# A change to a kernel

A Trainium2 kernel in Tile for eight cores. Each change is traced through the code before it is run; then its result is given, and at the end why.

## The inputs

From the reference program:

~~~python
kernel_name = 'mk_seq_preln_d1_jaxref_r4_9e9750'
~~~

The reference program's inputs, by name, type and shape, before any split over the cores:

~~~text
L0_attn_X: bfloat16 [2, 2048, 256]
L0_attn_Wq: bfloat16 [256, 256]
L0_attn_Wv: bfloat16 [256, 256]
L0_attn_q_norm_w: bfloat16 [16, 16]
L0_attn_v_norm_w: bfloat16 [16, 16]
L0_ffn_Wg: bfloat16 [256, 32]
L0_ffn_W1: bfloat16 [32, 256, 128]
L0_ffn_W2: bfloat16 [32, 128, 256]
L0_ffn_W3: bfloat16 [32, 256, 128]
L0_ffn_Ws1: bfloat16 [256, 256]
L0_ffn_Ws2: bfloat16 [256, 256]
L0_ffn_Ws3: bfloat16 [256, 256]
~~~

## The kernel

This version passes the check below.

~~~python
import contextlib
import numpy as np
import ml_dtypes
import concourse.bass as bass
import concourse.tile as tile
from concourse import mybir
from concourse.libnrt import PhysicalAddress, get_dma_mask_from_physical, logical_to_physical_core_id
F32 = mybir.dt.float32
BF = mybir.dt.bfloat16
ACTF = mybir.ActivationFunctionType
ALU = mybir.AluOpType
AX = mybir.AxisListType
GROUPS = [list(range(8))]
E = 32
CAP = 2048.0
CJ = 32
def input_shard_spec():
    return {"L0_attn_X": ("core_a", ("core_b", "hbm"), None)}
def _consts():
    p = np.arange(128)
    ident = np.eye(128)
    causal = (p[:, None] <= p[None, :]).astype(np.float64)
    strict = (p[:, None] < p[None, :]).astype(np.float64)
    bd = (p[:, None] // 16 == p[None, :] // 16).astype(np.float64)
    ones = np.ones((128, 128))
    even = ((p // 16) % 2 == 0).astype(np.float64)[:, None]
    hsel = np.zeros((128, 32))
    hsel[p, p // 16] = 1.0
    hsel[p, 16 + 8 + p // 16] = 1.0
    a = np.concatenate([ident, bd, hsel, even, 1 - even], axis=1)
    b = np.concatenate([causal, strict, ones], axis=1)
    cm = np.zeros((8, 128, 16), np.float32)
    for me in range(8):
        for r in range(8):
            cm[me, :, r] = float(r < me and r // 4 == me // 4)
            cm[me, :, 8 + r] = float(r < me)
    return a.astype(ml_dtypes.bfloat16), b.astype(ml_dtypes.bfloat16), cm.reshape(8 * 128, 16)
def MASK(src, dst):
    return get_dma_mask_from_physical(src, dst)
def kernel(tc: tile.TileContext, ins: dict, outs: list) -> None:
    nc = tc.nc
    x_in = ins["L0_attn_X"]
    out_rows = outs[0][:, :, :].rearrange("b l d -> (b l) d")
    ca_np, cb_np, cm_np = _consts()
    ca_d = nc.inline_tensor(ca_np, name="ca_d")
    cb_d = nc.inline_tensor(cb_np, name="cb_d")
    cm_d = nc.inline_tensor(cm_np, name="cm_d")
    PE, ACT, DVE, POOL, SP = (mybir.EngineType.PE, mybir.EngineType.Activation, mybir.EngineType.DVE,
                              mybir.EngineType.Pool, mybir.EngineType.SP)
    with contextlib.ExitStack() as st:
        big = st.enter_context(tc.sbuf_pool(name="big", bufs=1))
        wk = st.enter_context(tc.sbuf_pool(name="wk", bufs=3))
        ps = st.enter_context(tc.psum_pool(name="ps", bufs=4))
        def pw(shape, dt=F32):
            return ps.tile(shape, dt, name="w", tag="w", bufs=4)
        def pyt(shape, dt=F32):
            return ps.tile(shape, dt, name="y", tag="y", bufs=2)
        nc.scalar.preload_act_table_set("natural_log_exp_and_others")
        x = big.tile([128, 4, 256], BF, name="x")
        xr = x_in[0, :, :].rearrange("(t p) d -> p t d", p=128)
        for h in range(2):
            nc.sync.dma_start(out=x[:, 2 * h:2 * h + 2, :], in_=xr[:, 2 * h:2 * h + 2, :])
        ca = big.tile([128, ca_np.shape[1]], BF, name="ca")
        cb = big.tile([128, cb_np.shape[1]], BF, name="cb")
        wq = big.tile([128, 2, 256], BF, name="wq")
        wv = big.tile([128, 2, 256], BF, name="wv")
        qwc = big.tile([128, 2], BF, name="qwc")
        vwb = big.tile([128, 256], BF, name="vwb")
        cm = big.tile([128, 16], F32, name="cm")
        wg = big.tile([128, 2, E], BF, name="wg")
        ws1 = big.tile([128, 2, 256], BF, name="ws1")
        ws3 = big.tile([128, 2, 256], BF, name="ws3")
        ws2 = big.tile([128, 2, 256], BF, name="ws2")
        nc.scalar.dma_start(out=ca[:], in_=ca_d[:, :])
        nc.sync.dma_start(out=wv[:], in_=ins["L0_attn_Wv"][:, :].rearrange("(c p) d -> p c d", p=128))
        nc.scalar.dma_start(out=vwb[:], in_=ins["L0_attn_v_norm_w"][:, :].flatten().partition_broadcast(128))
        nc.scalar.dma_start(out=qwc[:], in_=ins["L0_attn_q_norm_w"][:, :].flatten().rearrange("(c p) -> p c", p=128))
        nc.sync.dma_start(out=wq[:], in_=ins["L0_attn_Wq"][:, :].rearrange("(c p) d -> p c d", p=128))
        pid = nc.sync.partition_id()
        nc.sync.dma_start(out=cm[:], in_=cm_d[bass.ds(pid * 128, 128), :])
        NU = 4
        wts = [big.tile([128, 3, 8, 256], BF, name=f"wts{u}") for u in range(NU)]
        def load_weights(u, k):
            es = slice(8 * u, 8 * u + 8)
            if k < 2:
                nc.sync.dma_start(out=wts[u][:, k, :, :].rearrange("p e (c h) -> p e c h", c=2),
                                  in_=ins["L0_ffn_W" + "13"[k]][es, :, :].rearrange("e (p c) h -> p e c h", c=2))
            else:
                nc.sync.dma_start(out=wts[u][:, 2, :, :], in_=ins["L0_ffn_W2"][es, :, :].rearrange("e p d -> p e d"))
        wload = [(u, k) for u in range(NU) for k in range(3)]
        EARLY = 4
        for (u, k) in wload[:EARLY]:
            load_weights(u, k)
            if (u, k) == (0, 0):
                nc.sync.dma_start(out=cb[:], in_=cb_d[:, :])
        def load_rest():
            nc.sync.dma_start(out=wg[:], in_=ins["L0_ffn_Wg"][:, :].rearrange("(p c) e -> p c e", c=2))
            nc.sync.dma_start(out=ws1[:], in_=ins["L0_ffn_Ws1"][:, :].rearrange("(p c) h -> p c h", c=2))
            nc.sync.dma_start(out=ws3[:], in_=ins["L0_ffn_Ws3"][:, :].rearrange("(p c) h -> p c h", c=2))
            nc.sync.dma_start(out=ws2[:], in_=ins["L0_ffn_Ws2"][:, :].rearrange("(c p) d -> p c d", p=128))
            for (u, k) in wload[EARLY:]:
                load_weights(u, k)
        ident = ca[:, 0:128]
        bd = ca[:, 128:256]
        hsel = [ca[:, 256 + 16 * c:272 + 16 * c] for c in range(2)]
        even = ca[:, 288:289]
        odd = ca[:, 289:290]
        causal = cb[:, 0:128]
        strict = cb[:, 128:256]
        ones = cb[:, 256:384]
        st.enter_context(tc.manual_schedule(engines={PE, ACT, DVE, POOL, SP}))
        every = big.tile([128, 8, 32], BF, name="every")
        coll1 = tc.collective(replica_groups=GROUPS, shared_outs=[every[:]], sems=1)
        cc1 = coll1.__enter__()
        zer = big.tile([128, 512], BF, name="zer")
        nc.vector.memset(zer[:], 0.0)
        eps = big.tile([128, 2], F32, name="eps")
        nc.vector.memset(eps[:, 0:1], 1e-5)
        nc.vector.memset(eps[:, 1:2], 1e-8)
        pwm = pw([128, 512])
        for _ in range(9):
            nc.tensor.matmul(pwm[:], lhsT=zer[:, 0:128], rhs=zer[:], start=True, stop=True)
        iota = big.tile([128, 4, CJ, 8], BF, name="iota")
        nc.gpsimd.iota(iota[:], pattern=[[0, 4], [1, CJ], [0, 8]], base=1, channel_multiplier=0,
                       allow_small_or_imprecise_dtypes=True)
        vwq = big.tile([128, 2, 128], BF, name="vwq")
        qeo = big.tile([128, 2, 2], F32, name="qeo")
        cmI = big.tile([128, 8, 128], BF, name="cmI")
        nc.gpsimd.tensor_tensor(out=qeo[:, :, 0], in0=qwc[:], in1=even.to_broadcast([128, 2]), op=ALU.mult)
        nc.gpsimd.tensor_tensor(out=qeo[:, :, 1], in0=qwc[:], in1=odd.to_broadcast([128, 2]), op=ALU.mult)
        stats = big.tile([128, 2, 4, 6], F32, name="stats")
        mv = big.tile([128, 2, 4, 2], F32, name="mv")
        rs = big.tile([128, 2, 4], F32, name="rs")
        nb = big.tile([128, 2, 4], F32, name="nb")
        def ln_stats(i, src, t):
            nc.vector.bn_stats(out=stats[:, i, t, :], in_=src[:, t, :])
            nc.vector.bn_aggr(out=mv[:, i, t, :], in_=stats[:, i, t, :])
        def rsqrt(dst, src, e, scale=1.0):
            nc.scalar.activation(out=dst, in_=src, func=ACTF.Ln, bias=eps[:, e:e + 1], scale=scale)
            nc.scalar.activation(out=dst, in_=dst, func=ACTF.Exp, scale=-0.5)
        def ln_rstd(i, hf):
            hs = slice(2 * hf, 2 * hf + 2)
            rsqrt(rs[:, i, hs], mv[:, i, hs, 1], 0)
        def ln_apply(i, src, dst, t, eng):
            if eng == "v":
                nc.vector.tensor_scalar(out=dst[:, t, :], in0=src[:, t, :], scalar1=mv[:, i, t, 0:1],
                                        scalar2=rs[:, i, t:t + 1], op0=ALU.subtract, op1=ALU.mult)
            else:
                nc.vector.scalar_tensor_tensor(out=nb[:, i, t:t + 1], in0=mv[:, i, t, 0:1], scalar=-1.0,
                                               in1=rs[:, i, t:t + 1], op0=ALU.mult, op1=ALU.mult)
                nc.scalar.activation(out=dst[:, t, :], in_=src[:, t, :], func=ACTF.Identity,
                                     scale=rs[:, i, t:t + 1], bias=nb[:, i, t:t + 1])
        def cp(eng, out, in_):
            if eng == "v":
                return nc.vector.tensor_copy(out=out, in_=in_)
            return nc.scalar.copy(out=out, in_=in_)
        xn = big.tile([128, 4, 256], BF, name="xn")
        wvT = big.tile([128, 2, 256], BF, name="wvT")
        wvs = big.tile([128, 2, 256], BF, name="wvs")
        wqT = big.tile([128, 2, 256], BF, name="wqT")
        xnT = big.tile([128, 2, 512], BF, name="xnT")
        qT = big.tile([128, 2, 512], BF, name="qT")
        sqT = big.tile([128, 2, 512], BF, name="sqT")
        kT = [big.tile([128, 2, 512], BF, name=f"kT{i}") for i in range(2)]
        vn = big.tile([128, 4, 256], BF, name="vn")
        rv = big.tile([128, 2, 32], F32, name="rv")
        rmsq = big.tile([128, 4, 16], F32, name="rmsq")
        rq = big.tile([128, 4, 16], F32, name="rq")
        xr = big.tile([128, 4, 256], BF, name="xr")
        Lb = [None] + [big.tile([128, 2, 128], BF, name=f"Lb{t}") for t in range(1, 4)]
        Sbd = big.tile([128, 2, 128], BF, name="Sbd")
        mine = big.tile([128, 32], BF, name="mine")
        x1 = big.tile([128, 4, 256], F32, name="x1")
        xf = big.tile([128, 4, 256], BF, name="xf")
        xfT = big.tile([128, 2, 512], BF, name="xfT")
        def flip_weight(w, wT):
            pt = pw([128, 2, 256], BF)
            for c in range(2):
                for o in range(2):
                    nc.tensor.transpose(pt[:, c, o * 128:(o + 1) * 128], w[:, o, c * 128:(c + 1) * 128], ident)
            nc.scalar.copy(out=wT[:], in_=pt[:])
        def transposes(src, hf, strided):
            pt = pw([128, 2, 256], BF)
            for c in range(2):
                for tt in range(2):
                    t = 2 * hf + tt
                    sl = src[:, t, c::2] if strided else src[:, t, c * 128:(c + 1) * 128]
                    nc.tensor.transpose(pt[:, c, tt * 128:(tt + 1) * 128], sl, ident)
            return pt
        def projT(wT, hf, alloc):
            p = alloc([128, 2, 256])
            for c in range(2):
                for k in range(2):
                    nc.tensor.matmul(p[:, c, :], lhsT=wT[:, k, c * 128:(c + 1) * 128],
                                     rhs=xnT[:, k, hf * 256:(hf + 1) * 256], start=(k == 0), stop=(k == 1))
            return p
        def pot(shape, dt=F32):
            return ps.tile(shape, dt, name="o", tag="o", bufs=2)
        for t in (0, 1):
            ln_stats(0, x, t)
        ln_rstd(0, 0)
        nc.vector.bn_stats(out=stats[:, 0, 2, :], in_=x[:, 2, :])
        nc.vector.bn_stats(out=stats[:, 0, 3, :], in_=x[:, 3, :])
        ln_apply(0, x, xn, 0, "v")
        ln_apply(0, x, xn, 1, "v")
        for t in (2, 3):
            nc.vector.bn_aggr(out=mv[:, 0, t, :], in_=stats[:, 0, t, :])
        ln_rstd(0, 1)
        flip_weight(wv, wvT)
        nc.gpsimd.tensor_tensor(out=wvs[:], in0=wvT[:], in1=vwb[:].unsqueeze(1).to_broadcast([128, 2, 256]),
                                op=ALU.mult)
        pt = transposes(xn, 0, False)
        cp("v", xnT[:, :, 0:256], pt[:])
        ln_apply(0, x, xn, 2, "v")
        ln_apply(0, x, xn, 3, "v")
        pt = transposes(xn, 1, False)
        cp("v", xnT[:, :, 256:512], pt[:])
        flip_weight(wq, wqT)
        for c in range(2):
            nc.gpsimd.tensor_tensor(out=vwq[:, c, :], in0=bd, in1=qwc[:, c:c + 1].to_broadcast([128, 128]), op=ALU.mult)
        nc.gpsimd.tensor_tensor(out=cmI[:], in0=ident.unsqueeze(1).to_broadcast([128, 8, 128]),
                                in1=cm[:, 0:8].unsqueeze(2).to_broadcast([128, 8, 128]), op=ALU.mult)
        sqv, pv = [], []
        for hf in range(2):
            p = projT(wvT, hf, pw)
            sq = wk.tile([128, 2, 256], BF, name="sq")
            nc.scalar.activation(out=sq[:], in_=p[:], func=ACTF.Square)
            sqv.append(sq)
        for c in range(2):
            for i in range(2):
                nc.vector.tensor_scalar(out=kT[i][:, c, :], in0=xnT[:, c, :], scalar1=qeo[:, c, i:i + 1],
                                        scalar2=None, op0=ALU.mult)
        for hf in range(2):
            p = pw([128, 2, 256])
            for tt in range(2):
                t = 2 * hf + tt
                for c in range(2):
                    nc.tensor.matmul(p[:, tt, :], lhsT=xnT[:, c, t * 128:(t + 1) * 128], rhs=wvs[:, c, :],
                                     start=(c == 0), stop=(c == 1))
            pv.append(p)
            pss = pyt([128, 2, 16])
            for tt in range(2):
                for c in range(2):
                    nc.tensor.matmul(pss[:, tt, :], lhsT=sqv[hf][:, c, tt * 128:(tt + 1) * 128], rhs=hsel[c],
                                     start=(c == 0), stop=(c == 1), skip_group_check=True)
            rsqrt(rv[:, hf, :], pss[:].rearrange("p t h -> p (t h)"), 1, 1.0 / 16)
        pq = [projT(wqT, hf, pot) for hf in range(2)]
        for hf in range(2):
            nc.scalar.copy(out=qT[:, :, hf * 256:(hf + 1) * 256], in_=pq[hf][:])
        for hf in range(2):
            nc.vector.tensor_tensor(
                out=vn[:, 2 * hf:2 * hf + 2, :].rearrange("p t (h d) -> p (t h) d", d=16),
                in0=pv[hf][:].rearrange("p t (h d) -> p (t h) d", d=16),
                in1=rv[:, hf, :].unsqueeze(2).to_broadcast([128, 32, 16]), op=ALU.mult)
        def state(n, alloc):
            pS = alloc([128, 2, 128])
            for t in range(n):
                for c in range(2):
                    nc.tensor.matmul(pS[:, c, :], lhsT=xn[:, t, c * 128:(c + 1) * 128],
                                     rhs=vn[:, t, c * 128:(c + 1) * 128], start=(t == 0 and c == 0),
                                     stop=(t == n - 1), skip_group_check=True)
            return pS
        ats, pas = {}, {}
        KEEP_WARM = ()
        def scores(k):
            score_mm(k)
            raw_mask(k)
        def fill(n):
            pf = pw([128, 512])
            for _ in range(n):
                nc.tensor.matmul(pf[:], lhsT=zer[:, 0:128], rhs=zer[:], start=True, stop=True)
        def score_mm(k):
            tp, kk = divmod(k, 8)
            c, g = divmod(kk, 4)
            pa = pw([128, 4, 128])
            if k in KEEP_WARM:
                nc.tensor.matmul(pa[:], lhsT=zer[:, 0:128], rhs=zer[:], start=True, stop=True, skip_group_check=True)
            for j in range(4):
                t, par = tp * 2 + j // 2, j % 2
                nc.tensor.matmul(pa[:, j, :],
                                 lhsT=kT[par][g * 32:(g + 1) * 32, c, t * 128:(t + 1) * 128],
                                 rhs=qT[g * 32:(g + 1) * 32, c, t * 128:(t + 1) * 128],
                                 start=True, stop=True, skip_group_check=True)
            pas[k] = pa
        def dve_mask(k):
            at = ats[k] = wk.tile([128, 4, 128], BF, name="at", bufs=14)
            nc.vector.tensor_tensor(out=at[:], in0=pas[k][:], in1=causal.unsqueeze(1).to_broadcast([128, 4, 128]),
                                    op=ALU.mult)
        def raw_mask(k):
            at = ats[k] = wk.tile([128, 4, 128], BF, name="at", bufs=14)
            raw = wk.tile([128, 4, 128], BF, name="raw", bufs=6)
            nc.scalar.copy(out=raw[:], in_=pas[k][:])
            nc.gpsimd.affine_select(out=at[:], in_=raw[:], pattern=[[0, 4], [1, 128]], base=0,
                                    channel_multiplier=-1, compare_op=ALU.is_ge, fill=0.0)
        def intra(k):
            tp, kk = divmod(k, 8)
            c, g = divmod(kk, 4)
            for j in range(4):
                t, h = tp * 2 + j // 2, c * 8 + g * 2 + j % 2
                nc.tensor.matmul(po[t][:, h * 16:(h + 1) * 16], lhsT=ats[k][:, j, :],
                                 rhs=vn[:, t, h * 16:(h + 1) * 16], start=False, stop=False, skip_group_check=True)
        def inter(t, S):
            for c in range(2):
                nc.tensor.matmul(po[t][:, c * 128:(c + 1) * 128], lhsT=qT[:, c, t * 128:(t + 1) * 128],
                                 rhs=S[:, c, :], start=False, stop=False, skip_group_check=True)
        def local_state(n):
            pS = state(n, pyt)
            nc.vector.tensor_tensor(out=Lb[n][:], in0=pS[:], in1=vwq[:], op=ALU.mult)
        scores(0)
        scores(1)
        pS = state(4, pw)
        nc.vector.tensor_tensor(out=sqT[:, :, 0:256], in0=qT[:, :, 0:256], in1=qT[:, :, 0:256], op=ALU.mult)
        tot = wk.tile([128, 2, 128], F32, name="tot", bufs=1)
        nc.vector.tensor_tensor(out=tot[:], in0=pS[:], in1=vwq[:], op=ALU.mult)
        with nc.allow_low_precision(reason="one nonzero term per sum"):
            nc.vector.tensor_reduce(out=mine[:].rearrange("p (c d) -> p c d", c=2),
                                    in_=tot[:].rearrange("p c (h d) -> p c d h", d=16), axis=AX.X, op=ALU.add)
        inc = cc1.remote_dma_broadcast_einops(every[:], mine[:], remote_sem=cc1.sems[0], repeat="R p f -> S p R f")
        cc1.wait_inc(cc1.sems[0], inc, acquire=[every[:]])
        coll1.__exit__(None, None, None)
        nc.sync.dma_start(out=wts[1][0:1, 1, 0, 0:1], in_=every[0:1, 0, 0:1])
        load_rest()
        po2 = [pot([128, 2, 256]) for _ in range(2)]
        po = [po2[t // 2][:, t % 2, :] for t in range(4)]
        def clear(i, n=1):
            for _ in range(n):
                nc.tensor.matmul(po2[i][:], lhsT=zer[:, 0:128], rhs=zer[:], start=True, stop=False,
                                 skip_group_check=True)
        def residual(i):
            ts_ = slice(2 * i, 2 * i + 2)
            nc.vector.tensor_tensor(out=xr[:, ts_, :].rearrange("p t (h d) -> p (t h) d", d=16),
                                    in0=x[:, ts_, :].rearrange("p t (h d) -> p (t h) d", d=16),
                                    in1=rmsq[:, ts_, :].rearrange("p t h -> p (t h)").unsqueeze(2)
                                    .to_broadcast([128, 32, 16]), op=ALU.mult)
        def add_residual(i):
            nc.tensor.matmul(po2[i][:], lhsT=ident, rhs=xr[:, 2 * i:2 * i + 2, :], start=False, stop=False,
                             skip_group_check=True)
        def query_scale():
            pss = pyt([128, 4, 16])
            for t in range(4):
                for c in range(2):
                    nc.tensor.matmul(pss[:, t, :], lhsT=sqT[:, c, t * 128:(t + 1) * 128], rhs=hsel[c],
                                     start=(c == 0), stop=(c == 1), skip_group_check=True)
            nc.scalar.activation(out=rq[:], in_=pss[:], func=ACTF.Ln, bias=eps[:, 1:2], scale=1.0 / 16)
            nc.scalar.activation(out=rmsq[:], in_=rq[:], func=ACTF.Exp, scale=0.5)
            nc.scalar.activation(out=rq[:], in_=rq[:], func=ACTF.Exp, scale=-0.5)
        def incoming():
            psin = pyt([128, 32])
            for r in range(8):
                nc.tensor.matmul(psin[:], lhsT=cmI[:, r, :], rhs=every[:, r, :], start=(r == 0), stop=(r == 7))
            nc.vector.tensor_tensor(
                out=Sbd[:].rearrange("p c (h d) -> p c h d", d=16),
                in0=bd.rearrange("p (h d) -> p h d", d=16).unsqueeze(1).to_broadcast([128, 2, 8, 16]),
                in1=psin[:].rearrange("p (c d) -> p c d", c=2).unsqueeze(2).to_broadcast([128, 2, 8, 16]),
                op=ALU.mult)
        def square_q(i):
            sl = slice(i * 256, (i + 1) * 256)
            nc.vector.tensor_tensor(out=sqT[:, :, sl], in0=qT[:, :, sl], in1=qT[:, :, sl], op=ALU.mult)
        scores(2)
        clear(0)
        square_q(1)
        scores(3)
        clear(0)
        scores(4)
        score_mm(5)
        dve_mask(5)
        clear(1, 2)
        scores(6)
        local_state(1)
        query_scale()
        score_mm(7)
        dve_mask(7)
        scores(8)
        scores(9)
        for k in (0, 1, 2, 3, 5):
            intra(k)
        incoming()
        residual(0)
        scores(10)
        score_mm(11)
        scores(12)
        for k in (4, 6, 7):
            intra(k)
        def attend(t):
            if t:
                inter(t, Lb[t])
            inter(t, Sbd)
        def settle(ts_):
            for t in ts_:
                nc.vector.tensor_tensor(out=x1[:, t, :].rearrange("p (h d) -> p h d", d=16),
                                        in0=po[t].rearrange("p (h d) -> p h d", d=16),
                                        in1=rq[:, t, :].unsqueeze(2).to_broadcast([128, 16, 16]), op=ALU.mult)
            for t in ts_:
                nc.vector.bn_stats(out=stats[:, 1, t, :], in_=x1[:, t, :])
            for t in ts_:
                nc.vector.bn_aggr(out=mv[:, 1, t, :], in_=stats[:, 1, t, :])
        wgp = big.tile([128, 2, 4, 8], BF, name="wgp")
        top = big.tile([128, 4, 8], F32, name="top")
        msk = big.tile([128, 4, E], BF, name="msk")
        rm = big.tile([128, 4, E], BF, name="rm")
        G = [big.tile([128, 4, CJ, 8], BF, name=f"G{t}") for t in range(4)]
        xg = [big.tile([128, 2, 2, 4, CJ, 8], BF, name=f"xg{h}") for h in range(2)]
        nmax = big.tile([128, 4], F32, name="nmax")
        sume = big.tile([128, 4], F32, name="sume")
        ex = big.tile([128, 4, E], F32, name="ex")
        hsh = [big.tile([128, 2, 256], BF, name=f"hsh{k}") for k in range(2)]
        plr = [None, None]
        def choose_logits(hf):
            ts_ = (2 * hf, 2 * hf + 1)
            hs = slice(2 * hf, 2 * hf + 2)
            plr[hf] = pyt([128, 2, 2, E])
            lgt, prk = plr[hf][:, 0, :, :], plr[hf][:, 1, :, :]
            for t in ts_:
                for c in range(2):
                    nc.tensor.matmul(lgt[:, t % 2, :], lhsT=xfT[:, c, t * 128:(t + 1) * 128],
                                     rhs=wgp[:, c, :, :].rearrange("p i g -> p (i g)"),
                                     start=(c == 0), stop=(c == 1), skip_group_check=True)
            for t in ts_:
                nc.vector.max(out=top[:, t, :], in_=lgt[:, t % 2, :])
            nc.vector.tensor_tensor(out=msk[:, hs, :], in0=lgt, in1=top[:, hs, 3:4].to_broadcast([128, 2, E]),
                                    op=ALU.is_ge)
        def choose_rank(hf):
            hs = slice(2 * hf, 2 * hf + 2)
            prk = plr[hf][:, 1, :, :]
            nc.tensor.matmul(prk, lhsT=strict, rhs=msk[:, hs, :], start=True, stop=True, skip_group_check=True)
            nc.vector.tensor_scalar(out=nmax[:, hs], in0=top[:, hs, 0], scalar1=-1.0, scalar2=None, op0=ALU.mult)
            nc.vector.scalar_tensor_tensor(out=rm[:, hs, :], in0=prk, scalar=1.0, in1=msk[:, hs, :],
                                           op0=ALU.add, op1=ALU.mult)
        def onehot(t, eng):
            eng.tensor_tensor(
                out=G[t][:], in0=rm[:, t, :].rearrange("p (i g) -> p i g", g=8).unsqueeze(2)
                .to_broadcast([128, 4, CJ, 8]), in1=iota[:], op=ALU.is_equal)
        def exps(hf):
            for t in (2 * hf, 2 * hf + 1):
                nc.scalar.activation(out=ex[:, t, :], in_=plr[hf][:, 0, t % 2, :], func=ACTF.Exp,
                                     bias=nmax[:, t:t + 1], accum_out=sume[:, t:t + 1])
        def gather(t, engs):
            n = 0
            for c in range(2):
                for k in range(2):
                    pg = pw([128, 512])
                    nc.tensor.matmul(pg[:], lhsT=xf[:, t, c::2],
                                     rhs=G[t][:, 2 * k:2 * k + 2, :, :].rearrange("p i j g -> p (i j g)"),
                                     start=True, stop=True, skip_group_check=True)
                    cp(engs[n], xg[t // 2][:, c, t % 2, 2 * k:2 * k + 2, :, :].rearrange("p i j g -> p (i j g)"), pg[:])
                    n += 1
        def shared_in(hf):
            sl = slice(hf * 256, (hf + 1) * 256)
            pg, pu = pw([128, 2, 256]), pw([128, 2, 256])
            for (p_, w_) in ((pg, ws1), (pu, ws3)):
                for k in range(2):
                    for c in range(2):
                        nc.tensor.matmul(p_[:, k, :], lhsT=w_[:, c, k * 128:(k + 1) * 128], rhs=xfT[:, c, sl],
                                         start=(c == 0), stop=(c == 1), skip_group_check=True)
            return pg, pu
        def shared_act(hf, pg, pu):
            s = wk.tile([128, 2, 256], BF, name="s")
            nc.scalar.activation(out=s[:], in_=pg[:], func=ACTF.Silu)
            nc.vector.tensor_tensor(out=hsh[hf][:], in0=s[:], in1=pu[:], op=ALU.mult)
        def shared_out(hf):
            for t in (2 * hf, 2 * hf + 1):
                for k in range(2):
                    nc.tensor.matmul(po[t], lhsT=hsh[hf][:, k, (t % 2) * 128:(t % 2 + 1) * 128], rhs=ws2[:, k, :],
                                     start=False, stop=False, skip_group_check=True)
        nc.gpsimd.tensor_copy(out=wgp[:].rearrange("p c i g -> p c g i"),
                              in_=wg[:].rearrange("p c (g i) -> p c g i", i=4))
        attend(0)
        attend(1)
        add_residual(0)
        scores(13)
        scores(14)
        scores(15)
        dve_mask(11)
        settle((0, 1))
        local_state(2)
        local_state(3)
        residual(1)
        ln_rstd(1, 0)
        ln_apply(1, x1, xf, 1, "a")
        ln_apply(1, x1, xf, 0, "v")
        for k in range(8, 14):
            intra(k)
        add_residual(1)
        attend(2)
        intra(14)
        intra(15)
        attend(3)
        pt0 = transposes(xf, 0, True)
        cp("a", xfT[:, :, 0:256], pt0[:])
        settle((2, 3))
        choose_logits(0)
        ln_rstd(1, 1)
        ln_apply(1, x1, xf, 3, "a")
        ln_apply(1, x1, xf, 2, "v")
        fill(2)
        choose_rank(0)
        onehot(0, nc.vector)
        pt1 = transposes(xf, 1, True)
        cp("a", xfT[:, :, 256:512], pt1[:])
        fill(2)
        choose_logits(1)
        gather(0, "aaaa")
        choose_rank(1)
        onehot(1, nc.vector)
        exps(0)
        exps(1)
        gather(1, "aava")
        onehot(2, nc.vector)
        onehot(3, nc.vector)
        clear(0)
        clear(1)
        cnt = big.tile([128, E], F32, name="cnt")
        cntall = big.tile([128, 8, E], F32, name="cntall")
        wf = big.tile([128, 4, E], F32, name="wf")
        wfb = big.tile([128, 4, E], BF, name="wfb")
        pc = pyt([128, 4, E])
        nc.tensor.matmul(pc[:], lhsT=ones, rhs=msk[:], start=True, stop=True, skip_group_check=True)
        cts = big.tile([128, 4, E], F32, name="cts")
        nc.vector.tensor_copy(out=cts[:], in_=pc[:])
        nc.vector.tensor_reduce(out=cnt[:], in_=cts[:].rearrange("p t e -> p e t"), axis=AX.X, op=ALU.add)
        nc.vector.reciprocal(out=sume[:], in_=sume[:])
        with tc.collective(replica_groups=GROUPS, shared_outs=[cntall[:]], sems=1) as cc:
            inc = cc.remote_dma_broadcast_einops(cntall[:], cnt[:], remote_sem=cc.sems[0], repeat="R p f -> S p R f")
            cc.wait_inc(cc.sems[0], inc, acquire=[cntall[:]])
        base = big.tile([128, 5, E], F32, name="base")
        def capacity():
            nc.gpsimd.tensor_tensor(out=ex[:], in0=ex[:], in1=msk[:], op=ALU.mult)
            nc.gpsimd.tensor_tensor(out=wf[:], in0=ex[:], in1=sume[:].unsqueeze(2).to_broadcast([128, 4, E]),
                                    op=ALU.mult)
            tmp2 = wk.tile([128, 8, E], F32, name="tmp2", bufs=1)
            nc.vector.tensor_tensor(out=tmp2[:], in0=cntall[:],
                                    in1=cm[:, 8:16].unsqueeze(2).to_broadcast([128, 8, E]), op=ALU.mult)
            nc.vector.tensor_reduce(out=base[:, 0, :], in_=tmp2[:].rearrange("p r f -> p f r"), axis=AX.X, op=ALU.add)
            for t in range(3):
                nc.gpsimd.tensor_tensor(out=base[:, t + 1, :], in0=base[:, t, :], in1=cts[:, t, :], op=ALU.add)
            nc.gpsimd.tensor_tensor(out=base[:, 0:4, :], in0=base[:, 0:4, :], in1=rm[:], op=ALU.add)
            nc.vector.scalar_tensor_tensor(out=wfb[:], in0=base[:, 0:4, :], scalar=CAP, in1=wf[:], op0=ALU.is_le,
                                           op1=ALU.mult)
        Gw = [big.tile([128, 4, CJ, 8], BF, name=f"Gw{t}") for t in range(4)]
        GwT = big.tile([128, 4, 8, 128], BF, name="GwT")
        ysb = [big.tile([128, NU, 2, 2, 256], BF, name=f"ysb{h}") for h in range(2)]
        def weigh(t):
            nc.gpsimd.tensor_tensor(
                out=Gw[t][:], in0=G[t][:], in1=wfb[:, t, :].rearrange("p (i g) -> p i g", g=8).unsqueeze(2)
                .to_broadcast([128, 4, CJ, 8]), op=ALU.mult)
        def flip(t):
            pt = pw([128, 8, 128], BF)
            gw = Gw[t][:].rearrange("p i j g -> p (i j g)")
            for g in range(8):
                nc.tensor.transpose(pt[:, g, :], gw[:, g::8], ident)
            cp("v" if t % 2 else "a", GwT[:, t, :, :], pt[:])
        def ffn_in(hf, u):
            pg, pu = pw([128, 2, 4, 64]), pw([128, 2, 4, 64])
            for (p_, k) in ((pg, 0), (pu, 1)):
                for gg in range(2):
                    for i in range(4):
                        for c in range(2):
                            nc.tensor.matmul(p_[:, gg, i, :],
                                             lhsT=wts[u][:, k, 4 * gg + i, c * 128:(c + 1) * 128],
                                             rhs=xg[hf][:, c, :, i, :, 2 * u + gg],
                                             start=(c == 0), stop=(c == 1), skip_group_check=True)
            s = wk.tile([128, 2, 4, 64], BF, name="s")
            nc.scalar.activation(out=s[:], in_=pg[:], func=ACTF.Silu)
            hh = wk.tile([128, 2, 4, 64], BF, name="hh")
            nc.vector.tensor_tensor(out=hh[:], in0=s[:], in1=pu[:], op=ALU.mult)
            return hh
        def ffn_out(hf, u, hh):
            for gg in range(2):
                py = pyt([128, 2, 256])
                for tt in range(2):
                    for i in range(4):
                        nc.tensor.matmul(py[32 * i:32 * i + 32, tt, :], lhsT=hh[:, gg, i, tt * 32:(tt + 1) * 32],
                                         rhs=wts[u][:, 2, 4 * gg + i, :], start=True, stop=True, skip_group_check=True)
                cp("v" if gg and u % 2 else "a", ysb[hf][:, u, gg, :, :], py[:])
        o = [big.tile([128, 256], BF, name=f"o{t}") for t in range(4)]
        allo = [big.tile([128, 8, 256], BF, name=f"allo{t}") for t in range(4)]
        rows = out_rows.rearrange("(r t p) d -> t p r d", t=4, p=128)
        phys = [[logical_to_physical_core_id(lg, n4, trn_type="TRN2") for lg in range(128)] for n4 in range(2)]
        n_arms = 128 if phys[0] == phys[1] else 512
        def scatter(t):
            hf, tt = t // 2, t % 2
            for u in range(NU):
                for gg in range(2):
                    nc.tensor.matmul(po[t], lhsT=GwT[:, t, 2 * u + gg, :], rhs=ysb[hf][:, u, gg, tt, :], start=False,
                                     stop=(u == NU - 1 and gg == 1), skip_group_check=True)
            nc.vector.tensor_tensor(out=o[t][:], in0=po[t], in1=x1[:, t, :], op=ALU.add)
        def ship(ts_):
            with tc.collective(replica_groups=GROUPS, shared_outs=[allo[t][:] for t in ts_], sems=len(ts_)) as cc:
                for arm in tc.SwitchCoreId([POOL, SP], n=n_arms):
                    lgc = arm.logical % 128
                    me = lgc % 8
                    ph = phys[arm.node_id_4 & 1]
                    dst = PhysicalAddress.from_phys(ph[lgc - me])
                    for k, t in enumerate(ts_):
                        cc.remote_dma(allo[t][:, me, :], o[t][:], remote_sem=cc.sems[k], pid=dst.pnc,
                                      routing_id=dst.rid, dma_engine_mask=MASK(ph[lgc], ph[lgc - me]))
                    if me == 0:
                        for k, t in enumerate(ts_):
                            n = sum(bin(MASK(ph[lgc + r], ph[lgc])).count("1") for r in range(8))
                            cc.wait_inc(cc.sems[k], n, acquire=[allo[t][:]])
                            nc.sync.dma_start(out=rows[t], in_=allo[t][:])
        hh = ffn_in(0, 0)
        sh = shared_in(0)
        shared_act(0, *sh)
        h2 = ffn_in(0, 1)
        ffn_out(0, 0, hh)
        hh = h2
        gather(2, "avav")
        shared_out(0)
        sh = shared_in(1)
        shared_act(1, *sh)
        capacity()
        for t in range(4):
            weigh(t)
        h2 = ffn_in(0, 2)
        ffn_out(0, 1, hh)
        hh = h2
        gather(3, "avav")
        shared_out(1)
        h2 = ffn_in(0, 3)
        ffn_out(0, 2, hh)
        hh = h2
        h2 = ffn_in(1, 0)
        ffn_out(0, NU - 1, hh)
        hh = h2
        flip(0)
        h2 = ffn_in(1, 1)
        flip(1)
        ffn_out(1, 0, hh)
        hh = h2
        scatter(0)
        h2 = ffn_in(1, 2)
        scatter(1)
        ffn_out(1, 1, hh)
        hh = h2
        flip(2)
        h2 = ffn_in(1, 3)
        flip(3)
        ffn_out(1, 2, hh)
        ffn_out(1, 3, h2)
        scatter(2)
        scatter(3)
        ship((0, 1, 2, 3))
~~~

## The check

Each version is built for the chip and then run in the instruction-level simulator with its race detector on. The run must end, and the outputs must be finite and agree with the reference within bounds. A version can fail by a data race, a semaphore race, a deadlock, NaN or inf, wrong values, a read of memory that it has not written, or a refusal by the build. The simulator fills memory that was never written with NaN and refuses most reads of bytes that still belong to an earlier tile. Tile gives a tile its slot at its first write; tiles of one tag take their slots in the order in which the code first writes them, while other ready work may be reordered; a deadlock over slots is found when the kernel is built.

## Change 1, to the kernel above

~~~diff
--- before.py
+++ after.py
@@ -523,6 +523,32 @@
             inc = cc.remote_dma_broadcast_einops(cntall[:], cnt[:], remote_sem=cc.sems[0], repeat="R p f -> S p R f")
             cc.wait_inc(cc.sems[0], inc, acquire=[cntall[:]])
         base = big.tile([128, 5, E], F32, name="base")
+        most = big.tile([128, 2], F32, name="most")
+        over = big.tile([128, 1], mybir.dt.int32, name="over")
+        nc.vector.tensor_reduce(out=most[:, 0:1], in_=cts[:].rearrange("p t e -> p (t e)"), axis=AX.X, op=ALU.max)
+        nc.vector.tensor_scalar(out=over[:], in0=most[:, 0:1], scalar1=float(CJ), scalar2=None, op0=ALU.is_gt)
+        def spill():
+            wo = big.tile([128, 4, E], F32, name="wo")
+            nc.vector.scalar_tensor_tensor(out=wo[:], in0=rm[:], scalar=float(CJ), in1=wfb[:], op0=ALU.is_gt, op1=ALU.mult)
+            for u in range(NU):
+                for e in range(8):
+                    col = (e % 4) * 8 + 2 * u + e // 4
+                    pg, pu = pw([128, 512]), pw([128, 512])
+                    for (p_, k) in ((pg, 0), (pu, 1)):
+                        for c in range(2):
+                            nc.tensor.matmul(p_[:], lhsT=wts[u][:, k, e, c * 128:(c + 1) * 128], rhs=xfT[:, c, :],
+                                             start=(c == 0), stop=(c == 1))
+                    s = wk.tile([128, 2, 4, 64], BF, name="s")
+                    hh = wk.tile([128, 2, 4, 64], BF, name="hh")
+                    nc.scalar.activation(out=s[:].rearrange("p a b c -> p (a b c)"), in_=pg[:], func=ACTF.Silu)
+                    h_ = hh[:].rearrange("p a b c -> p (a b c)")
+                    nc.vector.tensor_tensor(out=h_, in0=s[:].rearrange("p a b c -> p (a b c)"), in1=pu[:], op=ALU.mult)
+                    for t in range(4):
+                        py = pyt([128, 256])
+                        nc.tensor.matmul(py[:], lhsT=h_[:, t * 128:(t + 1) * 128], rhs=wts[u][:, 2, e, :],
+                                         start=True, stop=True)
+                        nc.vector.scalar_tensor_tensor(out=x1[:, t, :], in0=py[:], scalar=wo[:, t, col:col + 1],
+                                                       in1=x1[:, t, :], op0=ALU.mult, op1=ALU.add)
         def capacity():
             nc.gpsimd.tensor_tensor(out=ex[:], in0=ex[:], in1=msk[:], op=ALU.mult)
             nc.gpsimd.tensor_tensor(out=wf[:], in0=ex[:], in1=sume[:].unsqueeze(2).to_broadcast([128, 4, E]),
@@ -628,6 +654,9 @@
         flip(1)
         ffn_out(1, 0, hh)
         hh = h2
+        flag = nc.values_load(over[0:1, 0:1], engines=[PE, ACT, DVE, POOL, SP], min_val=0, max_val=1)
+        with tc.If(flag > 0):
+            spill()
         scatter(0)
         h2 = ffn_in(1, 2)
         scatter(1)
~~~

### Trace

1. The diff, hunk by hunk.
   - Hunk 1 adds `most` ([128, 2] F32) and `over` ([128, 1] int32) in pool `big`, and two DVE instructions from `cts` to `most` to `over`.
   - It also defines `spill()`. This writes `wo` (`big`), takes PSUM tags `w` and `y` and SBUF tags `s` and `hh`, and reads `rm`, `wfb`, `wts`, `xfT`. It updates `x1`.
   - Hunk 2 loads `over[0:1, 0:1]` into a register on five engines and runs `spill()` under `tc.If(flag > 0)`. This sits between `ffn_out(1, 0, hh)` and `scatter(0)`.
   - No collective or hand-set semaphore is touched.

2. Who writes the bytes behind the flag? `nc.vector.tensor_copy(out=cts[:], in_=pc[:])` writes all of `cts`, [128, 4, 32]. The max reads its 128 values per partition into `most[:, 0:1]`. `is_gt` against 32.0 gives 0 or 1, stored in `over`. Column 1 of `most` is never written, and never read either.
   The register is loaded from partition 0 only. `pc` is `lhsT=ones` times `msk`, so every partition holds the same column sums and partition 0 speaks for all. The value lies within `min_val=0, max_val=1`.

3. Are those operands legal? The reduce is fp32 to fp32 with max along the free axis, so no low-precision sum arises. `tensor_scalar` has an immediate and SBUF operands, and its int32 output holds 0 or 1, exact after DVE's fp32 compute. The chain most, over, register load is a read after write, partly on one engine. The Trainium skill warns that the DVE drain alone does not make that safe. The tiles carry tracked dependencies, and the load names `over` as an access pattern, so the waits are generated. The printed lines do not show the body of `values_load`.

4. Does SBUF still have room? In bytes per partition, padded to 32:
   - inputs and constants before `wts`: 9280; `wts`: 4 x 12288 = 49152, giving 58432;
   - `every` to `nb` (with `zer`, `iota`, `cmI`): 6528, giving 64960;
   - `xn` to `xfT`: 30528, giving 95488;
   - `wgp` to `hsh` (with G 8192 and xg 16384): 27968, giving 123456;
   - `cnt`, `cntall`, `wf`, `wfb`, `cts`, `base`: 3072, giving 126528;
   - `Gw`, `GwT`, `ysb`, `o`, `allo`: 51200, giving 177728;
   - `wk`: sq 3072, at 14336, raw 6144, tot 1024, s 3072, hh 3072, tmp2 1024 = 31744, giving 209472.

   The change adds 32 + 32 + 512 = 576, making 210048. The Trainium skill's SBUF page leaves about 208 KiB, so about 2,800 bytes remain. The new `s` and `hh` have the old shape, so those tags do not grow.

5. PSUM: tags `w` 4, `y` 2 and `o` 2 make eight banks. `pw([128, 512])` is 2048 bytes, one bank; `pyt([128, 256])` is 1024 bytes, within one bank. No tag gains a slot.

6. Can the slots deadlock inside the block? At the `If`, the outer `hh` holds the result of `ffn_in(1, 1)`, read only by `ffn_out(1, 1, hh)` after the block. So one of three `hh` slots is pinned throughout.
   Trip u=0, e=0 takes a second slot; its four `py` matmuls read it and it falls free. Trip e=1 takes the third or that one. Trip u=1, e=7 and the last, u=3, e=7, find the same two circulating. Slots come from a free pool, so no trip has to claim the pinned one. A strict rotation would bring the third trip to the pinned slot, but the allocation is described as a free pool.

7. Other tags: `s` has no live outer tile, because `ffn_in(1, 1)` consumed it. For `w`, each trip takes two banks, freed by Silu and by the DVE multiply. `flip(1)`'s tile is freed by its copy, which precedes the block. For `y`, `py` alternates over two banks, each freed by its DVE accumulate; `ffn_out(1, 0)` frees its two by copies beforehand. None waits for work after the block.

8. Do the open groups in `po2` suffer? `clear(0)` and `clear(1)` opened both `o` banks, and `shared_out` added to them. The new matmuls use `start=True`. That clears bits over their own bank only, and two live tiles never share a bank, so `po2` keeps its bits. The pairs `start=(c == 0)`, `stop=(c == 1)` form closed groups.

9. Operand shapes in `spill`. The gate matmul takes lhsT [128, 128] from `wts[u][:, k, e, c*128:...]` and `xfT[:, c, :]` of 512 columns, one bank. `xfT` was built with `src[:, t, c::2]`, and W1/W3 were loaded with row order `(p c)`, so row 2p+c meets feature 2p+c. `h_` is [128, 512]; its slice t*128 against W2 [128, 256] gives [128, 256].
   The final DVE instruction has one PSUM input, an SBUF `x1` and a [128, 1] fp32 pointer scalar, all starting at partition 0. That is legal.

10. Is the column right? `wgp` puts expert g*4+i at column i*8+g. For expert 8u+e, g = 2u + e//4 and i = e%4, so `col = (e % 4) * 8 + 2 * u + e // 4`. At u=3, e=7: 24 + 6 + 1 = 31, in range. At u=1, e=2: 16 + 2 = 18, expert 10 = 2*4+2. Agreed.

11. Is anything counted twice? `rm` is rank plus one; `iota` runs 1 to 32, so the one-hot path covers rm up to 32. `wo` keeps only rm above 32, times `wfb`, which already holds the routing weight and the CAP test. The sets are disjoint, and rm up to 128 is exact in bf16. Taken or skipped, the sum is correct.

12. Order around `x1` and `wfb`. `capacity()` writes `wfb` in code before the block, and only a call inside the block writes `wo`. The last earlier readers of `x1` are the layer-norm applies; `scatter(0)` reads it after the block. The updates form tracked read-modify-writes. `scatter` reads `x1` even when the block is skipped, where `settle` has already filled it. All four `wts` tiles were read by hf=0 work earlier, so their loads have landed.

13. Control flow: the load names PE, ACT, DVE, POOL and SP, covering every engine in `spill` and the whole manual schedule. Both earlier collectives are closed and `ship` opens later, so no remote semaphore increment lies inside the branch. Cores that decide differently differ only in time.

14. Weighing: no fault was found. The riskiest new access is the conditional use of tag `hh` while an outer tile is pinned, closed by `bufs=3` in `wk` with free-pool allocation. Next is the five-engine register load under manual scheduling, whose body is unseen. The forecast is a pass, with a slot deadlock or a build refusal as the remaining risk.

Verdict before the run: it passes the check (chance of passing: 73 in 100).

### Result

The version deadlocked.

~~~text
concourse.bass_interp.DeadlockException: Deadlock detected!
Tile hh_1174 (needed by I-1164, BassTileConditionalBlock from kernel.py::658) is waiting for a slot of tag 'hh' (without tag= or offset=, a tile's tag is its name) of pool 'wk' (bufs=3); only 1 of that tag's slots is held (by hh_1118), but this control-flow block can't start until as many are free as its body uses.
If the tiles on a line above must be live at the same time, raise bufs= for their tag or give some of them another tag.
Core 0, ins I-1871, InstMatmult from kernel.py::610 deadlocked waiting for instruction I-1164, BassTileConditionalBlock from kernel.py::658 to start in instruction I-1871
Core 0, ins I-1872, InstMatmult from kernel.py::610 deadlocked waiting for instruction I-1871, InstMatmult from kernel.py::610 to start in instruction I-1872
Core 0, ins I-1873, InstMatmult from kernel.py::610 deadlocked waiting for instruction I-1872, InstMatmult from kernel.py::610 to start in instruction I-1873
Core 0, ins I-1879, InstTensorTensor from kernel.py::612 deadlocked waiting for instruction I-1861, InstTensorScalarPtr from kernel.py::550 to complete in instruction I-1879
Core 0, ins I-1879, InstTensorTensor from kernel.py::612 deadlocked waiting for instruction I-1878,
~~~

## Trying a fix

The message says that the block at line 658, the added `tc.If`, cannot start: `hh_1118` holds one of the three `hh` slots of `wk`, and the block needs as many free as its body uses. `spill()` creates 32 `hh` tiles, so it claims all three. The holder is the result of `ffn_in(1, 1)`, read only by `ffn_out(1, 1, hh)` after the block. Since `scatter(0)` (line 610) waits behind the block on PE, that read is never reached. The added `If` sets this off; step 6 wrongly let trips circulate in two slots. The last line is cut. One repair is to leave no `hh` live across the block. Moving `ffn_out(1, 1, hh)` ahead of it does so without SBUF; a separate tag would cost space. Tags `s`, `w` and `y` hold no tile that is read later.

~~~diff
--- before.py
+++ after.py
@@ -655,4 +655,5 @@
         ffn_out(1, 0, hh)
         hh = h2
+        ffn_out(1, 1, hh)
         flag = nc.values_load(over[0:1, 0:1], engines=[PE, ACT, DVE, POOL, SP], min_val=0, max_val=1)
         with tc.If(flag > 0):
@@ -661,5 +662,4 @@
         h2 = ffn_in(1, 2)
         scatter(1)
-        ffn_out(1, 1, hh)
         hh = h2
         flip(2)
~~~

The last reader of the outer `hh` now precedes the block, so all three slots can come free. Its two `py` tiles are emptied by copies before the block, leaving both `y` slots free, and it writes only `ysb[1]` for u=1, which `scatter(2)` and `scatter(3)` read much later. SBUF stays at 210048 bytes per partition. The remaining risk is a fault hidden by the deadlock, such as the five-engine register load or the branch's accumulation into `x1`. A pass is likely. Chance of passing: 82 in 100.

The patched version passed the check.

The pass confirms that the slot deadlock is gone and that no further fault of the build hid behind it; the patched version was not run on a chip. It does not show that any core took the branch. The patch cures the fault. It gives up `scatter(0)`, `ffn_in(1, 2)` and `scatter(1)` as PE work ahead of `ffn_out(1, 1, hh)`. A separate tag with `bufs=1` for the body's `hh` is another place to mend.

## Why change 1 failed

The deciding rule is in the message: a control-flow block "can't start until as many are free as its body uses". The kernel before the change took no `hh` tile inside a control-flow block (its only one, the `tc.SwitchCoreId` in `ship`, takes none), so each `hh` waited only for one slot.

On a chip. The build stops while the instructions are being ordered, so no program exists and nothing reaches a chip.

The trace in hindsight. Step 6 reached the right place and closed it wrongly. It found that "one of three `hh` slots is pinned throughout", then argued trip by trip that "the same two circulating" suffice, because "Slots come from a free pool, so no trip has to claim the pinned one".

That assumes that the body's tiles are granted one at a time after the block has begun. A `tc.If` is scheduled as one unit, and the message shows that its slots are demanded before it starts. Three wanted against two free fails, whichever free slot a trip would choose.

Step 7 rests on the same trip-by-trip picture for `s`, `w` and `y`. Its observation that their earlier tiles are released before the block is the useful part, and the patched version puts `hh` in the same position. Step 14 kept slot deadlock as a risk but rested on step 6. The sums of step 4 recount correctly: 209472 + 576 = 210048.

To carry over. When tiles are allocated inside a `tc.If`, count for each tag of which the body uses no outer tile the slots that the whole body uses, up to `bufs`, against those free before the block. A tile of the same tag that is written before the block and read only after it, where `manual_schedule` keeps that order, makes a body that uses every slot unable to start.
